# Two-batch cross-attention followed by linear attention and a gated feed-forward

A Trainium2 kernel in raw Bass, and a series of changes to it. Each change is traced through the code, then its result is given.

For each of two batches the tensor queue projects context chunks into K and V units in PSUM banks 2 to 5, and the scalar, vector and pool queues split the results into high and low parts in `k_hi`, `k_lo` and `v_parts`. The sync queue stacks three 32-row K parts per head into one of four `k_slot` buffers, whose rows from `SR` on are set to one. Per head, `scores` and `maxima` find the row maximum, `max_row` puts its negative plus `LIFT` into the rows of `q_stack` from `SR` on, and `scores_t`, `exps`, `lows` and `weighted` form the softmax sums, which `gather` normalises. Counting semaphores order everything, and many buffers share bytes across phases. A tail on the same queues adds the residual, a linear attention and a gated feed-forward.

## The inputs

The reference program's inputs, by name, type and shape:

~~~text
x: float32 [2, 128, 512]
ctx_1024: float32 [2, 2048, 512]
L0_xattn_Wq: float32 [512, 512]
L0_xattn_bq: float32 [512]
L0_xattn_Wk: float32 [512, 512]
L0_xattn_bk: float32 [512]
L0_xattn_Wv: float32 [512, 512]
L0_xattn_bv: float32 [512]
L0_xattn_Wo: float32 [512, 512]
L0_xattn_bo: float32 [512]
L0_attn_W_Q: float32 [512, 512]
L0_attn_W_K: float32 [512, 512]
L0_attn_W_V: float32 [512, 512]
L0_ffn_W_r: float32 [512, 512]
L0_ffn_W_k: float32 [512, 512]
L0_ffn_W_v: float32 [512, 512]
L0_ffn_mu_r: float32 [512]
L0_ffn_mu_k: float32 [512]
~~~

## The kernel

This version passes the check below. Parts that the changes do not touch are left out, as marked.

~~~python
from contextlib import ExitStack
import concourse.bass as bass
from concourse import mybir
F32 = mybir.dt.float32
F32R = mybir.dt.float32r
BF16 = mybir.dt.bfloat16
F16 = mybir.dt.float16
ALU = mybir.AluOpType
ACT = mybir.ActivationFunctionType
AX_X = mybir.AxisListType.X
P = 128
B = 2
LQ = 128
D = 512
KT = D // P
LK = 2048
H = 16
HD = D // H
MT = D // P
HPT = P // HD
CH = 512
NCH = LK // CH
TT = CH // P
NKT = LK // P
UNITS = MT + TT
UB = 2
NSLOT = 4
VC = 3 * HD + 1
SR = 3 * HD
HALF = NKT // 2
FH = HALF * LQ
TG = P // H
NG = LQ // TG
EPS = 1e-5
SCALE = 1.0 / HD ** 0.5
LIFT = 14 * 0.6931471805599453 / SCALE
def perceiver(nc, x, ctx_t, wq, wk, wv, wo, w_q, w_k, w_v, f_r, f_k, f_v, cols, rows, ident, mask, out):
    v_dram = nc.dram_tensor("v_rows", [B, LQ, D], F32, kind="Internal").ap()
    wk_lo_dram = nc.dram_tensor("wk_lo_kept", [P, KT * D], F32, kind="Internal").ap()
    o_dram = nc.dram_tensor("mixed_rows", [B, LQ, D], F32, kind="Internal").ap()
    with ExitStack() as ctx:
        def sem(name):
            return ctx.enter_context(nc.semaphore(name))
        base = (nc.sbuf_base + 31) // 32 * 32
        at = [base]
        def place(name, shape, dt, size=None):
            n = 1
            for s in shape[1:]:
                n *= s
            n *= 2 if dt in (BF16, F16) else 4
            t = nc.alloc_sbuf_tensor_at(name, shape, dt, offset=at[0])
            at[0] += (n + 31) // 32 * 32
            return t
# ... lines 54 to 78 left out
        at[0] = both_end
        q_stack = place("q_stack", [P, H, LQ], F32R)
        qa = place("qa", [P, B, D], F32)
        r1 = place("r1", [P, 2, D], F32)
# ... lines 83 to 85 left out
        colt = place("colt", [P, 4, KT], F32)
        om = place("om", [P, 2, KT], F32)
        stat = place("stat", [P, 2, 6], F32)
        mv = place("mv", [P, 2, 2], F32)
        std = place("std", [P, 2], F32)
        rstd = place("rstd", [P, 2], F32)
        eps = place("eps", [P, 1], F32)
        pm = place("pm", [P, 4], F32)
        m_q = place("m_q", [P, 1], F32)
        rec = place("rec", [P, 4], F32)
        warm = place("warm", [P, 1], F32)
        assert at[0] <= nc.sbuf_top, (at[0], nc.sbuf_top)
        at[0] = v_at
        w_raw = place("w_raw", [P, 2, KT, D], F32)
        wq_sb = place("wq_sb", [P, KT, D], F32)
        x_in = place("x_in", [P, B, D], F32)
        xn0 = place("xn0", [P, B, D], F32)
# ... lines 103 to 151 left out
        ps = ctx.enter_context(nc.psum_tensor("ps", [P, 8, 512], F32))
        in_x, in_wq, in_wk, in_wv = sem("in_x"), sem("in_wq"), sem("in_wk"), sem("in_wv")
        in_small = sem("in_small")
        in_chunk = sem("in_chunk")
        q_stacked = sem("q_stacked")
        k_stacked = [sem(f"k_stacked{i}") for i in range(NSLOT)]
        wk_lo_kept = sem("wk_lo_kept")
        wk_lo_back = sem("wk_lo_back")
        eps_set = sem("eps_set")
        const_set = sem("const_set")
        ones_set = sem("ones_set")
        zeros_set = sem("zeros_set")
        exp_loaded = sem("exp_loaded")
        w_hi_set, w_lo_set = sem("w_hi_set"), sem("w_lo_set")
        ln_stat, ln_std, ln_out, ln_t, ln_tc = sem("ln_stat"), sem("ln_std"), sem("ln_out"), sem("ln_t"), sem("ln_tc")
        q_mm, q_out = sem("q_mm"), sem("q_out")
        q_hi_set, q_lo_set = sem("q_hi_set"), sem("q_lo_set")
        c_hi_set, c_lo_set = sem("c_hi_set"), sem("c_lo_set")
        unit_mm = sem("unit_mm")
        unit_hi = sem("unit_hi")
        unit_lo = sem("unit_lo")
        v_mid, v_low = sem("v_mid"), sem("v_low")
        s_mm, s_max = sem("s_mm"), sem("s_max")
        m_red, m_hi, m_lo, m_mm, m_row = sem("m_red"), sem("m_hi"), sem("m_lo"), sem("m_mm"), sem("m_row")
        st_mm, p_exp, pv_mm = sem("st_mm"), sem("p_exp"), sem("pv_mm")
        p_low = [sem("p_low_first"), sem("p_low_second")]
        a_out, dve_chain = sem("a_out"), sem("dve_chain")
        def k_slot(h):
            return k_stack[:, h % NSLOT, :] if h % NSLOT < 3 else k_stack3[:, :]
        def unit_no(b, c, u):
            return (b * NCH + c) * UNITS + u
        def v_units(n):
            return n // UNITS * TT + max(n % UNITS - MT, 0)
        T = {n: sem("t_" + n) for n in (
            "in_w0 in_w1 in_w2 in_w3 in_w4 in_w5 in_w6 in_x in_rows in_mask xo a a_tr a_tc y x1 std ln xn tr tc qkv mx sub "
            "exp v_sb v_st v_ld soft qt_mm q_tc k_tc g_mm g_m o_mm og o_st o_ld x2 std2 xn2 tr2 zero xp prev mix_k mix_r k_mm r_mm "
            "relu ka gate f_mm f_mul fin out chain pool om").split()}
        block = ctx.enter_context(nc.Block())
        NU = B * NCH * UNITS
        @block.sync
        def _(sp):
            def load_chunk(n):
                if n:
                    sp.wait_ge(c_hi_set, n)
                    sp.wait_ge(c_lo_set, n)
                if n == NCH:
                    sp.wait_ge(st_mm, 2 * (H - NSLOT + 1))
                sp.dma_start(c_raw[:, :, :], ctx_t[n]).then_inc(in_chunk, 16)
            sp.dma_start(w_raw[:, 0, :, :], wk).then_inc(in_wk, 16)
# ... lines 201 to 206 left out
            for b in range(B):
# ... lines 208 to 211 left out
                else:
                    sp.wait_ge(st_mm, 2 * H * b)
                    sp.wait_ge(wk_lo_kept, 16)
                    sp.dma_start(wk_lo[:, :, :].rearrange("p k n -> p (k n)").bitcast(F32), wk_lo_dram).then_inc(wk_lo_back, 16)
# ... lines 216 to 227 left out
                sp.wait_ge(unit_lo, n)
                sp.wait_ge(c_lo_set, (b + 1) * NCH)
                sp.wait_ge(wk_lo_kept, 16)
                for h in range(H):
                    g, m, j = b * H + h, h // HPT, h % HPT
                    if h == 2:
                        sp.wait_ge(unit_mm, (b + 1) * NCH * UNITS)
                    if h >= NSLOT:
                        sp.wait_ge(st_mm, 2 * (g - NSLOT + 1))
                    for r, part in enumerate((k_hi, k_lo, k_hi)):
                        sp.dma_start(k_slot(h)[HD * r:HD * r + HD, :].bitcast(F32),
                                     part[HD * j:HD * j + HD, m, :].bitcast(F32)).then_inc(k_stacked[h % NSLOT], 16)
                if b == B - 1:
                    sp.wait_ge(st_mm, 2 * B * H)
                    sp.dma_start(x_res[:, :, :], x.rearrange("(b p) d -> p b d", p=P)).then_inc(T["in_x"], 16)
                    sp.dma_start(bias_rows[:, :, :], rows).then_inc(T["in_rows"], 16)
                    sp.dma_start(maskt[:, :, :], mask).then_inc(T["in_mask"], 16)
                    for i in range(NSLOT):
                        sp.wait_ge(k_stacked[i], 48 * B * H // NSLOT)
                    for i, (t, w) in enumerate(((wo_sb, wo), (w_q_sb, w_q), (w_k_sb, w_k), (w_v_sb, w_v),
                                                (f_k_sb, f_k), (f_r_sb, f_r), (f_v_sb, f_v))):
# ... lines 249 to 264 left out
        def _(pe):
            def x_transposed():
                pe.wait_ge(in_small, 32)
                for t in range(B):
                    pe.wait_ge(ln_out, t + 1)
                    for kt in range(KT):
                        last = pe.transpose(ps[:, 6 + t, kt * P:kt * P + P], xn0[:, t, kt * P:kt * P + P], id32[:, :])
                    last.then_inc(ln_t, 1)
            def project_q():
                pe.wait_ge(in_wq, 16)
                pe.wait_ge(ln_tc, B)
                for m in range(MT):
                    for kt in range(KT):
                        last = pe.matmul(ps[:, (0, 1, 6, 7)[m], 0:B * LQ], wq_sb[:, kt, m * P:m * P + P],
                                         xn0_t[:, kt, :, :].rearrange("p b q -> p (b q)"), start=kt == 0, stop=kt == KT - 1)
                    last.then_inc(q_mm, 1)
            def project(b, c, u):
# ... lines 282 to 284 left out
                for i, (wh, xh) in enumerate(((0, 0), (0, 1), (1, 0))):
                    if u == 0 and i == 0:
                        pe.wait_ge(c_hi_set, b * NCH + c + 1)
                    if u == 0 and i == 1:
                        pe.wait_ge(c_lo_set, b * NCH + c + 1)
                    if n == 0 or n == MT:
                        pe.wait_ge(w_lo_set if wh else w_hi_set, 1 + (n == MT))
                    if b and c == 0 and u == 0 and wh:
                        pe.wait_ge(wk_lo_back, 16)
                    for kt in range(KT):
                        if u >= MT:
                            tt = u - MT
                            lhs = (c_lo if xh else c_hi)[:, s, kt, tt * P:tt * P + P]
                            rhs = (wv_lo if wh else wv_hi)[:, kt, :]
                        else:
                            lhs = (wk_lo if wh else wk_hi)[:, kt, u * P:u * P + P]
                            rhs = (c_lo if xh else c_hi)[:, s, kt, :]
                        last = pe.matmul(ps[:, UB + n % 4, :], lhs, rhs, start=i == 0 and kt == 0, stop=i == 2 and kt == KT - 1)
                last.then_inc(unit_mm, 1)
            def scores(b, h, pair):
                g = b * H + h
                if pair == 0:
                    pe.wait_ge(k_stacked[h % NSLOT], 48 * (g // NSLOT + 1))
                    if h < NSLOT:
                        pe.wait_ge(ones_set, NSLOT * b + h + 1)
                    if h == 0:
                        pe.wait_ge(zeros_set, b + 1)
                for i in (2 * pair, 2 * pair + 1):
                    s = 4 * g + i
                    if s >= 2:
                        pe.wait_ge(s_max, s - 1)
                    pe.matmul(ps[:, s % 2, :], q_stack[:, h, :], k_slot(h)[:, i * CH:(i + 1) * CH],
                              start=True, stop=True).then_inc(s_mm, 1)
            def max_row(b, h):
                g = b * H + h
                pe.wait_ge(m_lo, g + 1)
                if g:
                    pe.wait_ge(m_row, g)
                pe.matmul(ps[:, 7, 0:P], m_cols[:, g % 2, :], id_r[:, :], start=True, stop=True).then_inc(m_mm, 1)
            def scores_t(b, h, i):
                g = b * H + h
                x_ = 2 * g + i
                if i == 0:
                    pe.wait_ge(m_row, g + 1)
                if x_ >= 2:
                    pe.wait_ge(p_exp, 2 * (x_ - 1))
                for k in range(HALF):
                    kt = i * HALF + k
                    last = pe.matmul(ps[:, 2 + 2 * (x_ % 2) + k // 4, (k % 4) * LQ:(k % 4) * LQ + LQ],
                                     k_slot(h)[:, kt * P:kt * P + P], q_stack[:, h, :], start=True, stop=True)
                last.then_inc(st_mm, 1)
            def weighted(b, h, i):
                g = b * H + h
                x_ = 2 * g + i
                if g % HPT == 0 and i == 0 and g:
                    pe.wait_ge(a_out, g // HPT)
                col = (h % HPT) * VC
                pe.wait_ge(p_low[i], g + 1)
                for k in range(HALF):
                    kt = i * HALF + k
                    pe.matmul(ps[:, 6, col:col + VC], p_hi[:, x_ % 3, k * LQ:k * LQ + LQ],
                              v_parts[:, kt, h, :], start=kt == 0, stop=False)
                    last = pe.matmul(ps[:, 6, col + HD:col + VC], p_lo[:, x_ % 3, k * LQ:k * LQ + LQ],
                                     v_parts[:, kt, h, HD:VC], start=False, stop=kt == NKT - 1)
                last.then_inc(pv_mm, 1)
            for b in range(B):
                for c in range(NCH):
                    for u in range(UNITS):
                        project(b, c, u)
                        if b == 0 and c == 0 and u == MT - 1:
                            x_transposed()
                        if b == 0 and c == 0 and u == MT + 1:
                            project_q()
                        if c == NCH - 1 and u >= MT + 1:
                            if u == MT + 1:
                                pe.wait_ge(q_stacked, 16 * 12 * (b + 1))
                            if u < UNITS - 1:
                                scores(b, 0, u - MT - 1)
                max_row(b, 0)
                scores(b, 1, 0)
                pe.wait_ge(unit_lo, (b + 1) * NCH * UNITS)
                scores_t(b, 0, 0)
                scores(b, 1, 1)
                scores(b, 2, 0)
                scores_t(b, 0, 1)
                max_row(b, 1)
                scores(b, 2, 1)
                max_row(b, 2)
                pe.wait_ge(v_low, (b + 1) * NCH * TT)
                pe.wait_ge(const_set, 1)
                for h in range(1, H):
                    for i in range(2):
                        scores_t(b, h, i)
                        if h + 2 < H:
                            scores(b, h + 2, i)
                        weighted(b, h - 1, i)
                    if h + 2 < H:
                        max_row(b, h + 2)
                for i in range(2):
                    weighted(b, H - 1, i)
            def gemm(o, lhs, rhs):
                for kt in range(KT):
                    last = pe.matmul(o, lhs(kt), rhs(kt), start=kt == 0, stop=kt == KT - 1)
                return last
            def transposes(t, src, done):
                for kt in range(KT):
                    last = pe.transpose(ps[:, t, kt * P:kt * P + P], src[:, t, kt * P:kt * P + P], id32[:, :])
                last.then_inc(done, 1)
# ... lines 393 to 459 left out
        def _(act):
            def chunk_hi(n):
                act.wait_ge(in_chunk, 16 * (n + 1))
                if n % NCH >= 2:
                    act.wait_ge(unit_mm, (n - 1) * UNITS)
                elif n >= NCH:
                    act.wait_ge(st_mm, 2 * (n // NCH * H - NSLOT + 2 + n % NCH))
                act.activation(c_hi[:, n % 2, :, :], c_raw[:, :, :], ACT.Copy).then_inc(c_hi_set, 1)
            def x_std():
                act.wait_ge(eps_set, 1)
                for t in range(B):
                    act.wait_ge(ln_stat, t + 1)
                    act.activation(std[:, t:t + 1], mv[:, t, 1:2], ACT.Sqrt, bias=eps[:, :]).then_inc(ln_std, 1)
            def x_transposed():
                for t in range(B):
                    act.wait_ge(ln_t, t + 1)
                    act.activation(xn0_t[:, :, t, :], ps[:, 6 + t, :].rearrange("p (k q) -> p k q", k=KT), ACT.Copy).then_inc(ln_tc, 1)
            def project_q():
                for m in range(MT):
                    act.wait_ge(q_mm, m + 1)
                    act.activation(qa[:, :, m * P:m * P + P],
                                   ps[:, (0, 1, 6, 7)[m], 0:B * LQ].rearrange("p (b q) -> p b q", b=B),
                                   ACT.Identity, bias=colt[:, 0, m:m + 1]).then_inc(q_out, 1)
                act.wait_ge(q_out, MT)
            def q_high(b):
                if b:
                    act.wait_ge(pv_mm, 2 * H * b)
                act.activation(q_hi[:, :], qa[:, b, :], ACT.Copy).then_inc(q_hi_set, 1)
            def v_middle(n):
                v = v_units(n)
                act.wait_ge(unit_lo, n + 1)
                act.activation(v_parts[:, v % NKT, :, 2 * HD:3 * HD],
                               r1[:, v % 2, :].rearrange("p (h e) -> p h e", h=H), ACT.Copy).then_inc(v_mid, 1)
            def exps(g, i):
                x_ = 2 * g + i
                act.wait_ge(st_mm, x_ + 1)
                src = ps[:, 2 + 2 * (x_ % 2):4 + 2 * (x_ % 2), :].rearrange("p b c -> p (b c)")
                if g:
                    act.wait_ge(p_low[i], g)
                act.activation(p_full[:, x_ % 2, :], src, ACT.Exp, scale=SCALE).then_inc(p_exp, 1)
                if x_ >= 3:
                    act.wait_ge(pv_mm, x_ - 2)
                act.activation(p_hi[:, x_ % 3, :], src, ACT.Exp, scale=SCALE).then_inc(p_exp, 1)
            def max_row(b, h):
                g = b * H + h
                act.wait_ge(m_mm, g + 1)
                act.activation(q_stack[SR:P, h, :], ps[SR:P, 7, 0:LQ], ACT.Copy).then_inc(m_row, 1)
            act.wait_ge(in_wk, 16)
            act.activation(wk_hi[:, :, :], w_raw[:, 0, :, :], ACT.Copy).then_inc(w_hi_set, 1)
            chunk_hi(0)
            act.wait_ge(in_wv, 16)
            act.activation(wv_hi[:, :, :], w_raw[:, 1, :, :], ACT.Copy).then_inc(w_hi_set, 1)
            x_std()
            act.wait_ge(in_small, 32)
            for b in range(B):
                if b:
                    chunk_hi(b * NCH)
                    q_high(b)
                for c in range(NCH):
                    for u in range(UNITS):
                        n = unit_no(b, c, u)
                        if c == NCH - 1 and u == MT:
                            if b:
                                act.wait_ge(exp_loaded, b)
                            act.activation(warm[:, :], eps[:, :], ACT.Exp).then_inc(exp_loaded, 1)
                        act.wait_ge(unit_mm, n + 1)
                        if u >= MT:
                            if n == MT:
                                act.wait_ge(w_lo_set, 2)
                            act.activation(v_parts[:, c * TT + u - MT, :, HD:2 * HD],
                                           ps[:, UB + n % 4, :].rearrange("p (h e) -> p h e", h=H), ACT.Copy).then_inc(unit_hi, 1)
                            if u > MT:
                                v_middle(n - 1)
                            if u == UNITS - 1:
                                v_middle(n)
                        else:
                            act.activation(k_hi[:, u, c * CH:(c + 1) * CH], ps[:, UB + n % 4, :], ACT.Identity,
                                           bias=colt[:, 1, u:u + 1]).then_inc(unit_hi, 1)
                        if b == 0 and c == 0 and u == MT - 1:
                            x_transposed()
                        if b == 0 and c == 0 and u == MT + 1:
                            project_q()
                            q_high(0)
                        if u == 1 and c + 1 < NCH:
                            chunk_hi(b * NCH + c + 1)
                max_row(b, 0)
                exps(b * H, 0)
                exps(b * H, 1)
                max_row(b, 1)
                for h in range(1, H):
                    exps(b * H + h, 0)
                    if h + 1 < H:
                        max_row(b, h + 1)
                    exps(b * H + h, 1)
            for t in range(B):
                act.wait_ge(T["a_tr"], t + 1)
                act.activation(a_tt[:, t, :, :].rearrange("p k q -> p (k q)"), ps[:, t, :], ACT.Copy).then_inc(T["a_tc"], 1)
            for t in range(B):
                act.wait_ge(T["ln"], t + 1)
                act.activation(std[:, t:t + 1], mv[:, t, 1:2], ACT.Sqrt, bias=eps[:, :]).then_inc(T["std"], 1)
            for t in range(B):
                act.wait_ge(T["tr"], t + 1)
                act.activation(xn1_t[:, t, :, :].rearrange("p k q -> p (k q)"), ps[:, t, :], ACT.Copy).then_inc(T["tc"], 1)
            for t in range(B):
                act.wait_ge(T["qkv"], 3 * t + 1)
                act.activation(v_sb[:, t, :], ps[:, 4 + 3 * t, :], ACT.Copy).then_inc(T["v_sb"], 1)
                for i, s_ in enumerate((sk, sq)):
                    act.wait_ge(T["sub"], 2 * t + i + 1)
                    act.activation(s_[:, t, :], s_[:, t, :], ACT.Exp).then_inc(T["exp"], 1)
            for t in range(B):
                for i in range(4):
                    act.wait_ge(T["qt_mm"], 8 * t + 2 * i + 1)
                    act.activation(q_t[:, t, :, 4 * i:4 * i + 4].rearrange("p q h -> p h q"),
                                   ps[0:HD, 2, :].rearrange("p (h q) -> p h q", h=4), ACT.Copy).then_inc(T["q_tc"], 1)
                act.wait_ge(T["o_mm"], t + 1)
                act.activation(og[:, t, :, :].rearrange("p g e -> p (g e)"), ps[:, (4, 7)[t], :], ACT.Copy).then_inc(T["og"], 1)
            for t in range(B):
                act.wait_ge(T["x2"], 2 * t + 2)
                act.activation(std[:, t:t + 1], mv[:, t, 1:2], ACT.Sqrt, bias=eps[:, :]).then_inc(T["std2"], 1)
            act.wait_ge(T["zero"], 1)
            for t in range(B):
                act.wait_ge(T["tr2"], t + 1)
                act.activation(xp_t[:, :, t, 1:LQ + 1], ps[:, t, :].rearrange("p (k q) -> p k q", k=KT), ACT.Copy).then_inc(T["xp"], 1)
            act.wait_ge(T["xp"], B)
            act.wait_ge(T["om"], 1)
            for i in (1, 0):
                for kt in range(KT):
                    act.activation(prev[:, i, kt, :, :], xp_t[:, kt, :, 0:LQ], ACT.Copy, scale=om[:, i, kt:kt + 1]).then_inc(T["prev"], 1)
            for m in range(MT):
                act.wait_ge(T["k_mm"], m + 1)
# ... lines 590 to 594 left out
        def _(dve):
            chain = [0]
            def link(ins):
                chain[0] += 1
                ins.then_inc(dve_chain, 1)
                dve.wait_ge(dve_chain, chain[0])
            dve.memset(eps[:, :], EPS).then_inc(eps_set, 1)
            def chunk_lo(n):
                dve.wait_ge(c_hi_set, n + 1)
                if n // NCH and n % NCH < 2:
                    if n % NCH == 0:
                        dve.wait_ge(p_low[0], H * (n // NCH))
                        dve.wait_ge(p_low[1], H * (n // NCH))
                    else:
                        dve.wait_ge(pv_mm, 2 * H * (n // NCH))
                dve.tensor_tensor(c_lo[:, n % 2, :, :], c_raw[:, :, :], c_hi[:, n % 2, :, :].bitcast(F32),
                                  ALU.subtract).then_inc(c_lo_set, 1)
            def x_norm():
                dve.wait_ge(in_x, 16)
                for t in range(B):
                    link(dve.bn_stats(stat[:, t, :], x_in[:, t, :]))
                    dve.bn_aggr(mv[:, t, :], stat[:, t, :]).then_inc(ln_stat, 1)
                dve.wait_ge(ln_stat, B)
                for t in range(B):
                    dve.wait_ge(ln_std, t + 1)
                    link(dve.reciprocal(rstd[:, t:t + 1], std[:, t:t + 1]))
                    dve.tensor_scalar(xn0[:, t, :], x_in[:, t, :], mv[:, t, 0:1], rstd[:, t:t + 1],
                                      ALU.subtract, ALU.mult).then_inc(ln_out, 1)
                dve.wait_ge(in_small, 32)
                link(dve.tensor_copy(id_r[:, :], id32[:, :]))
            def q_low(b):
                dve.wait_ge(q_hi_set, b + 1)
                dve.tensor_tensor(q_lo[:, :], qa[:, b, :], q_hi[:, :].bitcast(F32), ALU.subtract).then_inc(q_lo_set, 1)
            def maxima(b, h, pair):
                g = b * H + h
                if g and pair == 0:
                    dve.wait_ge(m_lo, g)
                for i in (2 * pair, 2 * pair + 1):
                    dve.wait_ge(s_mm, 4 * g + i + 1)
                    dve.tensor_reduce(pm[:, i:i + 1], ps[:, (4 * g + i) % 2, :], AX_X, ALU.max).then_inc(s_max, 1)
            def maximum(b, h):
                g = b * H + h
                dve.wait_ge(s_max, 4 * g + 4)
                dve.tensor_reduce(m_q[:, :], pm[:, :], AX_X, ALU.max).then_inc(m_red, 1)
                dve.wait_ge(m_red, g + 1)
                if g >= 2:
                    dve.wait_ge(m_mm, g - 1)
                dve.tensor_scalar(m_cols[:, g % 2, SR:SR + 1], m_q[:, :], -1.0, LIFT, ALU.mult, ALU.add).then_inc(m_hi, 1)
                dve.tensor_scalar(pm[:, 0:1], m_q[:, :], -1.0, LIFT, ALU.mult, ALU.add).then_inc(m_hi, 1)
                dve.wait_ge(m_hi, 2 * g + 2)
                dve.tensor_tensor(m_cols[:, g % 2, SR + 1:SR + 2], pm[:, 0:1],
                                  m_cols[:, g % 2, SR:SR + 1].bitcast(F32), ALU.subtract).then_inc(m_lo, 1)
            def lows(b, h):
                x_ = 2 * (b * H + h)
                dve.wait_ge(p_exp, 2 * (x_ + 1))
                if x_ >= 3:
                    dve.wait_ge(pv_mm, x_ - 2)
                dve.tensor_tensor(p_lo[:, x_ % 3, :], p_full[:, 0, :], p_hi[:, x_ % 3, :], ALU.subtract).then_inc(p_low[0], 1)
            def gather(b, m):
                k = b * MT + m
                dve.wait_ge(pv_mm, 2 * HPT * (k + 1))
                acc = ps[:, 6, 0:HPT * VC].rearrange("p (j c) -> p j c", j=HPT)
                dst = qa[:, b, m * P:m * P + P].rearrange("p (j e) -> p j e", j=HPT)
                link(dve.tensor_reduce(dst, acc[:, :, 0:3 * HD].rearrange("p j (c e) -> p j e c", c=3), AX_X, ALU.add))
                link(dve.reciprocal(rec[:, :], acc[:, :, VC - 1]))
                for j in range(HPT):
                    last = dve.tensor_scalar(dst[:, j, :], dst[:, j, :], rec[:, j:j + 1], None, ALU.mult)
                last.then_inc(a_out, 1)
                dve.wait_ge(a_out, k + 1)
            dve.wait_ge(w_hi_set, 1)
            dve.tensor_tensor(wk_lo[:, :, :], w_raw[:, 0, :, :], wk_hi[:, :, :].bitcast(F32), ALU.subtract).then_inc(w_lo_set, 1)
            chunk_lo(0)
            dve.wait_ge(w_hi_set, 2)
            dve.tensor_tensor(wv_lo[:, :, :], w_raw[:, 1, :, :], wv_hi[:, :, :].bitcast(F32), ALU.subtract).then_inc(w_lo_set, 1)
            x_norm()
            for b in range(B):
# ... lines 671 to 674 left out
                for c in range(NCH):
                    for u in range(UNITS):
                        n = unit_no(b, c, u)
                        dve.wait_ge(unit_hi, n + 1)
                        if u >= MT:
                            v = v_units(n)
                            if v >= 2:
                                dve.wait_ge(v_low, v - 1)
                            dve.tensor_tensor(r1[:, v % 2, :].rearrange("p (h e) -> p h e", h=H),
                                              ps[:, UB + n % 4, :].rearrange("p (h e) -> p h e", h=H),
                                              v_parts[:, v % NKT, :, HD:2 * HD], ALU.subtract).then_inc(unit_lo, 1)
                        else:
                            dve.scalar_tensor_tensor(k_lo[:, u, c * CH:(c + 1) * CH], ps[:, UB + n % 4, :], colt[:, 1, u:u + 1],
                                                     k_hi[:, u, c * CH:(c + 1) * CH].bitcast(F32),
                                                     ALU.add, ALU.subtract).then_inc(unit_lo, 1)
                        if b == 0 and c == 0 and u == MT + 1:
                            q_low(0)
                        if u == 1 and c + 1 < NCH:
                            chunk_lo(b * NCH + c + 1)
                        if c == NCH - 1 and MT + 1 <= u < UNITS - 1:
                            if b == 0:
                                dve.wait_ge(const_set, 2)
# ... lines 697 to 701 left out
                maximum(b, 1)
                for h in range(H):
                    if h >= 5 and (h - 5) % HPT == 0:
                        gather(b, (h - 5) // HPT)
                    if h + 2 < H:
                        maxima(b, h + 2, 0)
                    if h + 2 < H:
                        maxima(b, h + 2, 1)
                        maximum(b, h + 2)
                    lows(b, h)
            gather(B - 1, MT - 1)
            dve.wait_ge(T["in_rows"], 16)
            for t in range(B):
                dve.tensor_tensor(a_t[:, t, :], qa[:, t, :], bias_rows[:, 0, :], ALU.add).then_inc(T["a"], 1)
            def layernorm(t, src, dst, stat_done, std_done, out_done):
                link(dve.bn_stats(stat[:, t, :], src[:, t, :]))
                dve.bn_aggr(mv[:, t, :], stat[:, t, :]).then_inc(stat_done, 1)
            def normalise(t, src, dst, std_done, out_done):
                dve.wait_ge(std_done, t + 1)
                link(dve.reciprocal(rstd[:, t:t + 1], std[:, t:t + 1]))
                dve.tensor_scalar(dst[:, t, :], src[:, t, :], mv[:, t, 0:1], rstd[:, t:t + 1],
                                  ALU.subtract, ALU.mult).then_inc(out_done, 1)
            dve.wait_ge(T["xo"], 2)
            for t in range(B):
# ... lines 726 to 731 left out
            def groups(t, i):
                bank = (4 + 3 * t + 1 + i) % 8
                s_ = (sk, sq)[i]
                if i == 0:
                    v = lambda a: a.rearrange("p (h e) -> p e h", h=H)
                    lo, hi = 0, HD
                else:
                    v = lambda a: a.rearrange("p (h e) -> p h e", h=H)
                    lo, hi = HD, HD + H
                return v(ps[:, bank, :]), v(s_[:, t, :]), slice(lo, hi)
            def spread(a, n):
                return a.unsqueeze(2).to_broadcast([P, a.shape[1], n])
            dve.wait_ge(m_mm, B * H)
            for t in range(B):
                for i in range(2):
                    dve.wait_ge(T["qkv"], 3 * t + i + 2)
                    src, dst, c = groups(t, i)
                    link(dve.tensor_reduce(mx[:, t, c], src, AX_X, ALU.max))
                    dve.tensor_tensor(dst, src, spread(mx[:, t, c], src.shape[2]), ALU.subtract).then_inc(T["sub"], 1)
            for t in range(B):
                for i in range(2):
# ... lines 753 to 792 left out
        def _(pool):
            def v_lowest(n):
                v = v_units(n)
                pool.wait_ge(v_mid, v + 1)
                pool.tensor_tensor(v_parts[:, v % NKT, :, 0:HD], r1[:, v % 2, :].rearrange("p (h e) -> p h e", h=H),
                                   v_parts[:, v % NKT, :, 2 * HD:3 * HD], ALU.subtract).then_inc(v_low, 1)
            def ones(b, i):
                pool.memset(k_slot(i)[SR:P, :].bitcast(F32), 1.0).then_inc(ones_set, 1)
                pool.wait_ge(ones_set, NSLOT * b + i + 1)
            for b in range(B):
                for c in range(NCH):
                    if c == 1:
                        if b:
                            pool.wait_ge(st_mm, 2 * H * b)
                        else:
                            pool.wait_ge(T["om"], 1)
                        pool.wait_ge(v_low, v_units(unit_no(b, c, 0)))
                        pool.memset(q_stack[SR:P, :, :].bitcast(F32), 0.0).then_inc(zeros_set, 1)
                        pool.wait_ge(zeros_set, b + 1)
                    for u in range(MT, UNITS):
                        v_lowest(unit_no(b, c, u))
                        if c == NCH - 1 and u < MT + 2:
                            pool.wait_ge(c_lo_set, (b + 1) * NCH)
                            pool.wait_ge(unit_mm, unit_no(b, c, 0))
                            pool.wait_ge(v_low, v_units(unit_no(b, c, u)) + 1)
                            ones(b, u - MT)
                    if b == 0 and c == 0:
                        pool.wait_ge(q_mm, MT)
                        pool.wait_ge(v_low, TT)
                        pool.memset(v_parts[:, :, :, VC - 1], 1.0).then_inc(const_set, 1)
                        pool.memset(m_cols[:, :, :].bitcast(F32), 0.0).then_inc(const_set, 1)
                        pool.wait_ge(in_small, 32)
                        pool.tensor_scalar(om[:, :, :], colt[:, 2:4, :], -1.0, 1.0, ALU.mult, ALU.add).then_inc(T["om"], 1)
                pool.wait_ge(unit_mm, (b + 1) * NCH * UNITS)
                pool.wait_ge(v_low, (b + 1) * NCH * TT)
                pool.wait_ge(wk_lo_kept, 16)
                ones(b, 2)
                ones(b, 3)
                for h in range(H):
                    x_ = 2 * (b * H + h) + 1
                    pool.wait_ge(p_exp, 2 * (x_ + 1))
                    if x_ >= 3:
                        pool.wait_ge(pv_mm, x_ - 2)
                    pool.tensor_tensor(p_lo[:, x_ % 3, :], p_full[:, 1, :], p_hi[:, x_ % 3, :], ALU.subtract).then_inc(p_low[1], 1)
            pool.wait_ge(T["in_x"], 16)
            pool.wait_ge(T["in_rows"], 16)
            for t in range(B):
                pool.tensor_tensor(xo[:, t, :], x_res[:, t, :], bias_rows[:, 1, :], ALU.add).then_inc(T["xo"], 1)
            pool.wait_ge(pv_mm, 2 * B * H)
            pool.memset(xp_t[:, :, :, 0:1], 0.0).then_inc(T["zero"], 1)
def kernel(**inputs):
# ... lines 844 to 847 left out
    def tiles(w):
        return np.ascontiguousarray(w.reshape(KT, P, D).transpose(1, 0, 2))
    def col(v):
        return v.reshape(KT, P).T
    ctx_in = a["ctx_1024"].reshape(B * NCH, CH, KT, P).transpose(0, 3, 2, 1)
    block = np.kron(np.eye(TG, dtype=np.float32), np.ones((H, H), np.float32))
    data = {
# ... lines 855 to 867 left out
    for name, v in data.items():
        v = np.ascontiguousarray(v)
        arrays[f"in_{name}"] = v
        args.append(nc.dram_tensor(f"in_{name}", v.shape, F32, kind="ExternalInput").ap())
    out = nc.dram_tensor("out", [B * LQ, D], F32, kind="ExternalOutput").ap()
# ... lines 873 to 876 left out
~~~

## The check

Each version is built for the chip and then run in the instruction-level simulator with its race detector on. The run must end, and the outputs must be finite and agree with the reference within bounds. A version can fail by a data race (a PSUM bank conflict among them), a semaphore race, a deadlock, NaN or inf, wrong values, a read of memory that it has not written, or a refusal by the build. The simulator fills memory that was never written with NaN and refuses most reads of bytes that still belong to an earlier tile.

## Change 1, to the kernel above

~~~diff
--- before.py
+++ after.py
@@ -305,15 +305,11 @@
                 g = b * H + h
                 if pair == 0:
                     pe.wait_ge(k_stacked[h % NSLOT], 48 * (g // NSLOT + 1))
-                    if h < NSLOT:
-                        pe.wait_ge(ones_set, NSLOT * b + h + 1)
-                    if h == 0:
-                        pe.wait_ge(zeros_set, b + 1)
                 for i in (2 * pair, 2 * pair + 1):
                     s = 4 * g + i
                     if s >= 2:
                         pe.wait_ge(s_max, s - 1)
-                    pe.matmul(ps[:, s % 2, :], q_stack[:, h, :], k_slot(h)[:, i * CH:(i + 1) * CH],
+                    pe.matmul(ps[:, s % 2, :], q_stack[0:SR, h, :], k_slot(h)[0:SR, i * CH:(i + 1) * CH],
                               start=True, stop=True).then_inc(s_mm, 1)
             def max_row(b, h):
                 g = b * H + h
@@ -326,6 +322,8 @@
                 x_ = 2 * g + i
                 if i == 0:
                     pe.wait_ge(m_row, g + 1)
+                    if h < NSLOT:
+                        pe.wait_ge(ones_set, NSLOT * b + h + 1)
                 if x_ >= 2:
                     pe.wait_ge(p_exp, 2 * (x_ - 1))
                 for k in range(HALF):
~~~

The change makes `scores` contract over only rows `0:SR` of `q_stack` and `k_slot`, drops its waits on `zeros_set` and `ones_set`, and makes `scores_t` wait on `ones_set`. Two things are to be checked: whether the zero memset of `q_stack[SR:P]` still completes before `max_row` writes those rows, and whether every first read of `k_slot` rows `SR:P` comes after `ones`.

On the pool queue `pool.memset(q_stack[SR:P, :, :].bitcast(F32), 0.0)` stands at `c == 1` before `pool.wait_ge(zeros_set, b + 1)`, so `v_low` passes 16b+4 only once the memset has completed. The scalar queue issues `max_row(b, 0)` after the last `v_middle`, whose `act.wait_ge(unit_lo, n + 1)` needs 32b+32. The vector subtraction that raises this count first passes `dve.wait_ge(v_low, v - 1)` with v = 16b+15, a count of 16b+14. The memset is therefore finished before `max_row` writes.

`scores` stops at row 95, and the rows it leaves out held zeros times ones. `scores_t` reads all 128 rows, and at `i == 0` of heads 0 to 3 it waits for `ones_set` 4b+h+1. `ones` waits after each memset, so that count covers slots 0 to h. For h of 4 and above, the slot loads rewrite rows 0 to 95 only. The pool's waits ahead of `ones` in batch b are on `v_mid`, `c_lo_set`, `unit_mm`, `wk_lo_kept` and the pool's own counts, in batch 0 also on `q_mm` and `in_small`, and in batch 1 on batch 0's `st_mm`, so the count does not depend on the `scores_t` that awaits it.

Verdict: it passes the check.

Result: the version passed the check.

## Change 2, to the kernel above

This one passes the check and is taken as given; some later changes start from it.

~~~diff
--- before.py
+++ after.py
@@ -173,8 +173,7 @@
         v_mid, v_low = sem("v_mid"), sem("v_low")
         s_mm, s_max = sem("s_mm"), sem("s_max")
         m_red, m_hi, m_lo, m_mm, m_row = sem("m_red"), sem("m_hi"), sem("m_lo"), sem("m_mm"), sem("m_row")
-        st_mm, p_exp, pv_mm = sem("st_mm"), sem("p_exp"), sem("pv_mm")
-        p_low = [sem("p_low_first"), sem("p_low_second")]
+        st_mm, p_exp, p_low, pv_mm = sem("st_mm"), sem("p_exp"), sem("p_low"), sem("pv_mm")
         a_out, dve_chain = sem("a_out"), sem("dve_chain")
         def k_slot(h):
             return k_stack[:, h % NSLOT, :] if h % NSLOT < 3 else k_stack3[:, :]
@@ -339,7 +338,7 @@
                 if g % HPT == 0 and i == 0 and g:
                     pe.wait_ge(a_out, g // HPT)
                 col = (h % HPT) * VC
-                pe.wait_ge(p_low[i], g + 1)
+                pe.wait_ge(p_low, x_ + 1)
                 for k in range(HALF):
                     kt = i * HALF + k
                     pe.matmul(ps[:, 6, col:col + VC], p_hi[:, x_ % 3, k * LQ:k * LQ + LQ],
@@ -494,8 +493,8 @@
                 x_ = 2 * g + i
                 act.wait_ge(st_mm, x_ + 1)
                 src = ps[:, 2 + 2 * (x_ % 2):4 + 2 * (x_ % 2), :].rearrange("p b c -> p (b c)")
-                if g:
-                    act.wait_ge(p_low[i], g)
+                if x_ >= 2:
+                    act.wait_ge(p_low, x_ - 1)
                 act.activation(p_full[:, x_ % 2, :], src, ACT.Exp, scale=SCALE).then_inc(p_exp, 1)
                 if x_ >= 3:
                     act.wait_ge(pv_mm, x_ - 2)
@@ -602,11 +601,7 @@
             def chunk_lo(n):
                 dve.wait_ge(c_hi_set, n + 1)
                 if n // NCH and n % NCH < 2:
-                    if n % NCH == 0:
-                        dve.wait_ge(p_low[0], H * (n // NCH))
-                        dve.wait_ge(p_low[1], H * (n // NCH))
-                    else:
-                        dve.wait_ge(pv_mm, 2 * H * (n // NCH))
+                    dve.wait_ge(p_low if n % NCH == 0 else pv_mm, 2 * H * (n // NCH))
                 dve.tensor_tensor(c_lo[:, n % 2, :, :], c_raw[:, :, :], c_hi[:, n % 2, :, :].bitcast(F32),
                                   ALU.subtract).then_inc(c_lo_set, 1)
             def x_norm():
@@ -644,12 +639,12 @@
                 dve.wait_ge(m_hi, 2 * g + 2)
                 dve.tensor_tensor(m_cols[:, g % 2, SR + 1:SR + 2], pm[:, 0:1],
                                   m_cols[:, g % 2, SR:SR + 1].bitcast(F32), ALU.subtract).then_inc(m_lo, 1)
-            def lows(b, h):
-                x_ = 2 * (b * H + h)
+            def lows(b, h, i):
+                x_ = 2 * (b * H + h) + i
                 dve.wait_ge(p_exp, 2 * (x_ + 1))
                 if x_ >= 3:
                     dve.wait_ge(pv_mm, x_ - 2)
-                dve.tensor_tensor(p_lo[:, x_ % 3, :], p_full[:, 0, :], p_hi[:, x_ % 3, :], ALU.subtract).then_inc(p_low[0], 1)
+                dve.tensor_tensor(p_lo[:, x_ % 3, :], p_full[:, x_ % 2, :], p_hi[:, x_ % 3, :], ALU.subtract).then_inc(p_low, 1)
             def gather(b, m):
                 k = b * MT + m
                 dve.wait_ge(pv_mm, 2 * HPT * (k + 1))
@@ -705,10 +700,13 @@
                         gather(b, (h - 5) // HPT)
                     if h + 2 < H:
                         maxima(b, h + 2, 0)
+                    if h:
+                        lows(b, h - 1, 1)
                     if h + 2 < H:
                         maxima(b, h + 2, 1)
                         maximum(b, h + 2)
-                    lows(b, h)
+                    lows(b, h, 0)
+                lows(b, H - 1, 1)
             gather(B - 1, MT - 1)
             dve.wait_ge(T["in_rows"], 16)
             for t in range(B):
@@ -828,12 +826,6 @@
                 pool.wait_ge(wk_lo_kept, 16)
                 ones(b, 2)
                 ones(b, 3)
-                for h in range(H):
-                    x_ = 2 * (b * H + h) + 1
-                    pool.wait_ge(p_exp, 2 * (x_ + 1))
-                    if x_ >= 3:
-                        pool.wait_ge(pv_mm, x_ - 2)
-                    pool.tensor_tensor(p_lo[:, x_ % 3, :], p_full[:, 1, :], p_hi[:, x_ % 3, :], ALU.subtract).then_inc(p_low[1], 1)
             pool.wait_ge(T["in_x"], 16)
             pool.wait_ge(T["in_rows"], 16)
             for t in range(B):
~~~

## Change 3, on top of change 2

~~~diff
--- before.py
+++ after.py
@@ -27,6 +27,7 @@
 NSLOT = 4
 VC = 3 * HD + 1
 SR = 3 * HD
+SM = SR + 2
 HALF = NKT // 2
 FH = HALF * LQ
 TG = P // H
@@ -93,7 +94,6 @@
         pm = place("pm", [P, 4], F32)
         m_q = place("m_q", [P, 1], F32)
         rec = place("rec", [P, 4], F32)
-        warm = place("warm", [P, 1], F32)
         assert at[0] <= nc.sbuf_top, (at[0], nc.sbuf_top)
         at[0] = v_at
         w_raw = place("w_raw", [P, 2, KT, D], F32)
@@ -160,8 +160,6 @@
         eps_set = sem("eps_set")
         const_set = sem("const_set")
         ones_set = sem("ones_set")
-        zeros_set = sem("zeros_set")
-        exp_loaded = sem("exp_loaded")
         w_hi_set, w_lo_set = sem("w_hi_set"), sem("w_lo_set")
         ln_stat, ln_std, ln_out, ln_t, ln_tc = sem("ln_stat"), sem("ln_std"), sem("ln_out"), sem("ln_t"), sem("ln_tc")
         q_mm, q_out = sem("q_mm"), sem("q_out")
@@ -304,15 +302,11 @@
                 g = b * H + h
                 if pair == 0:
                     pe.wait_ge(k_stacked[h % NSLOT], 48 * (g // NSLOT + 1))
-                    if h < NSLOT:
-                        pe.wait_ge(ones_set, NSLOT * b + h + 1)
-                    if h == 0:
-                        pe.wait_ge(zeros_set, b + 1)
                 for i in (2 * pair, 2 * pair + 1):
                     s = 4 * g + i
                     if s >= 2:
                         pe.wait_ge(s_max, s - 1)
-                    pe.matmul(ps[:, s % 2, :], q_stack[:, h, :], k_slot(h)[:, i * CH:(i + 1) * CH],
+                    pe.matmul(ps[:, s % 2, :], q_stack[0:SR, h, :], k_slot(h)[0:SR, i * CH:(i + 1) * CH],
                               start=True, stop=True).then_inc(s_mm, 1)
             def max_row(b, h):
                 g = b * H + h
@@ -325,12 +319,14 @@
                 x_ = 2 * g + i
                 if i == 0:
                     pe.wait_ge(m_row, g + 1)
+                    if h < NSLOT:
+                        pe.wait_ge(ones_set, NSLOT * b + h + 1)
                 if x_ >= 2:
                     pe.wait_ge(p_exp, 2 * (x_ - 1))
                 for k in range(HALF):
                     kt = i * HALF + k
                     last = pe.matmul(ps[:, 2 + 2 * (x_ % 2) + k // 4, (k % 4) * LQ:(k % 4) * LQ + LQ],
-                                     k_slot(h)[:, kt * P:kt * P + P], q_stack[:, h, :], start=True, stop=True)
+                                     k_slot(h)[0:SM, kt * P:kt * P + P], q_stack[0:SM, h, :], start=True, stop=True)
                 last.then_inc(st_mm, 1)
             def weighted(b, h, i):
                 g = b * H + h
@@ -502,7 +498,7 @@
             def max_row(b, h):
                 g = b * H + h
                 act.wait_ge(m_mm, g + 1)
-                act.activation(q_stack[SR:P, h, :], ps[SR:P, 7, 0:LQ], ACT.Copy).then_inc(m_row, 1)
+                act.activation(q_stack[SR:SM, h, :], ps[SR:SM, 7, 0:LQ], ACT.Copy).then_inc(m_row, 1)
             act.wait_ge(in_wk, 16)
             act.activation(wk_hi[:, :, :], w_raw[:, 0, :, :], ACT.Copy).then_inc(w_hi_set, 1)
             chunk_hi(0)
@@ -517,10 +513,6 @@
                 for c in range(NCH):
                     for u in range(UNITS):
                         n = unit_no(b, c, u)
-                        if c == NCH - 1 and u == MT:
-                            if b:
-                                act.wait_ge(exp_loaded, b)
-                            act.activation(warm[:, :], eps[:, :], ACT.Exp).then_inc(exp_loaded, 1)
                         act.wait_ge(unit_mm, n + 1)
                         if u >= MT:
                             if n == MT:
@@ -542,12 +534,10 @@
                         if u == 1 and c + 1 < NCH:
                             chunk_hi(b * NCH + c + 1)
                 max_row(b, 0)
-                exps(b * H, 0)
-                exps(b * H, 1)
                 max_row(b, 1)
-                for h in range(1, H):
+                for h in range(H):
                     exps(b * H + h, 0)
-                    if h + 1 < H:
+                    if 2 <= h + 1 < H:
                         max_row(b, h + 1)
                     exps(b * H + h, 1)
             for t in range(B):
@@ -794,26 +784,10 @@
                 pool.wait_ge(v_mid, v + 1)
                 pool.tensor_tensor(v_parts[:, v % NKT, :, 0:HD], r1[:, v % 2, :].rearrange("p (h e) -> p h e", h=H),
                                    v_parts[:, v % NKT, :, 2 * HD:3 * HD], ALU.subtract).then_inc(v_low, 1)
-            def ones(b, i):
-                pool.memset(k_slot(i)[SR:P, :].bitcast(F32), 1.0).then_inc(ones_set, 1)
-                pool.wait_ge(ones_set, NSLOT * b + i + 1)
             for b in range(B):
                 for c in range(NCH):
-                    if c == 1:
-                        if b:
-                            pool.wait_ge(st_mm, 2 * H * b)
-                        else:
-                            pool.wait_ge(T["om"], 1)
-                        pool.wait_ge(v_low, v_units(unit_no(b, c, 0)))
-                        pool.memset(q_stack[SR:P, :, :].bitcast(F32), 0.0).then_inc(zeros_set, 1)
-                        pool.wait_ge(zeros_set, b + 1)
                     for u in range(MT, UNITS):
                         v_lowest(unit_no(b, c, u))
-                        if c == NCH - 1 and u < MT + 2:
-                            pool.wait_ge(c_lo_set, (b + 1) * NCH)
-                            pool.wait_ge(unit_mm, unit_no(b, c, 0))
-                            pool.wait_ge(v_low, v_units(unit_no(b, c, u)) + 1)
-                            ones(b, u - MT)
                     if b == 0 and c == 0:
                         pool.wait_ge(q_mm, MT)
                         pool.wait_ge(v_low, TT)
@@ -824,8 +798,10 @@
                 pool.wait_ge(unit_mm, (b + 1) * NCH * UNITS)
                 pool.wait_ge(v_low, (b + 1) * NCH * TT)
                 pool.wait_ge(wk_lo_kept, 16)
-                ones(b, 2)
-                ones(b, 3)
+                for i in range(NSLOT):
+                    if b or i:
+                        pool.wait_ge(ones_set, NSLOT * b + i)
+                    pool.memset(k_slot(i)[SR:SM, :].bitcast(F32), 1.0).then_inc(ones_set, 1)
             pool.wait_ge(T["in_x"], 16)
             pool.wait_ge(T["in_rows"], 16)
             for t in range(B):
~~~

The change limits `scores` to `SR` rows and `scores_t` to `SM`, removes the zero memset and warm-up `Exp`, moves the ones memsets later, and puts `max_row(b, 1)` before the first `exps`. Two things are to be checked: whether those memsets are ordered against all other users of the `k_slot` bytes, and whether `max_row(b, 1)` can complete before any `exps` of its batch.

The reuse waits show what the slots share: reloading `c_raw` needs `st_mm` 26, `chunk_hi` needs 28 and 30, and reloading `wk_lo` needs 32, the last `scores_t` of slots 0 to 3. The memsets follow `unit_mm` 32(b+1). This ends every `project` read of `c_hi` and `wk_lo`, and `project` passed `c_lo_set` 4(b+1), so `c_raw` is read out. `wk_lo_kept` ends the store. In batch 1 `unit_mm` 33 needs `wk_lo_back`, loaded after `st_mm` 32, so batch 0's readers are done. Slot loads write rows 0 to 95, the memsets rows 96 and 97, and for heads 0 to 3 `scores_t` reads `0:SM` after `ones_set` 4b+h+1. The memsets are ordered.

Ahead of `max_row(b, 1)` the tensor queue runs both `scores_t` of head 0. Their `p_exp` waits are absent in batch 0 and are 62 and 64 in batch 1, all from batch 0. `m_row` 16b+1 comes from `max_row(b, 0)`, first on the scalar queue after the batch's units, and `m_lo` 16b+2 from `maximum(b, 1)`, ahead of the vector loop with `lows`. The new wait on `ones_set` 4b+1 rests on `unit_mm`, `v_low` and `wk_lo_kept`, and `scores(b, 2, 0)` on head 1's maxima, none of them behind an `exps` of the batch. `m_mm` reaches 16b+2 without an `exps` of the batch.

Verdict: it passes the check.

Result: the version passed the check.

## Change 4, on top of change 2

~~~diff
--- before.py
+++ after.py
@@ -312,7 +312,7 @@
                     s = 4 * g + i
                     if s >= 2:
                         pe.wait_ge(s_max, s - 1)
-                    pe.matmul(ps[:, s % 2, :], q_stack[:, h, :], k_slot(h)[:, i * CH:(i + 1) * CH],
+                    pe.matmul(ps[:, s % 2, :], q_stack[0:SR, h, :], k_slot(h)[0:SR, i * CH:(i + 1) * CH],
                               start=True, stop=True).then_inc(s_mm, 1)
             def max_row(b, h):
                 g = b * H + h
@@ -325,6 +325,8 @@
                 x_ = 2 * g + i
                 if i == 0:
                     pe.wait_ge(m_row, g + 1)
+                    if h < NSLOT:
+                        pe.wait_ge(ones_set, NSLOT * b + h + 1)
                 if x_ >= 2:
                     pe.wait_ge(p_exp, 2 * (x_ - 1))
                 for k in range(HALF):
~~~

The change makes `scores` contract over only rows `0:SR` of `q_stack` and `k_slot`, and adds a wait on `ones_set` to `scores_t` while keeping the existing waits in `scores`. Two things are to be checked: whether rows `SR:P` contributed nothing to the maxima taken from `scores`, and whether the count awaited in `scores_t` is always reached without depending on that `scores_t`.

Rows `SR:P` of `q_stack` are zeroed by the pool memset behind `zeros_set`, and `scores(b, 0, 0)` still awaits it. For head h the scalar `max_row` overwrites them after `m_mm` g+1. That matmul needs `m_lo` g+1, and `maximum` starts from `dve.wait_ge(s_max, 4 * g + 4)`, after all four `scores` matmuls of the head. Those matmuls therefore met zeros against ones, products of zero. With rows `0:SR` the sums in banks 0 and 1 are the same, and `maxima` reads the same values. The 96 rows are the three 32-row loads that `k_stacked` counts as 48.

The new wait asks for `ones_set` 4b+h+1. `scores(b, h, 0)` awaits the same count earlier on the same queue: heads 0 to 2 before the main loop, head 3 in its h = 1 iteration, ahead of `scores_t(b, 3, 0)`. The pool's waits before `ones` in batch b are on `v_mid`, `c_lo_set`, `unit_mm`, `wk_lo_kept` and the pool's own counts, in batch 0 also on `q_mm` and `in_small`, and in batch 1 on `st_mm` 2·H·b, which counts batch 0. The count is reached without that `scores_t`.

Verdict: it passes the check.

Result: the version passed the check.

## Change 5, on top of change 3

~~~diff
--- before.py
+++ after.py
@@ -326,7 +326,7 @@
                 for k in range(HALF):
                     kt = i * HALF + k
                     last = pe.matmul(ps[:, 2 + 2 * (x_ % 2) + k // 4, (k % 4) * LQ:(k % 4) * LQ + LQ],
-                                     k_slot(h)[0:SM, kt * P:kt * P + P], q_stack[0:SM, h, :], start=True, stop=True)
+                                     k_slot(h)[:, kt * P:kt * P + P], q_stack[:, h, :], start=True, stop=True)
                 last.then_inc(st_mm, 1)
             def weighted(b, h, i):
                 g = b * H + h
@@ -357,22 +357,18 @@
                                 scores(b, 0, u - MT - 1)
                 max_row(b, 0)
                 scores(b, 1, 0)
+                scores(b, 1, 1)
+                max_row(b, 1)
                 pe.wait_ge(unit_lo, (b + 1) * NCH * UNITS)
-                scores_t(b, 0, 0)
-                scores(b, 1, 1)
-                scores(b, 2, 0)
-                scores_t(b, 0, 1)
-                max_row(b, 1)
-                scores(b, 2, 1)
-                max_row(b, 2)
                 pe.wait_ge(v_low, (b + 1) * NCH * TT)
                 pe.wait_ge(const_set, 1)
-                for h in range(1, H):
+                for h in range(H):
                     for i in range(2):
                         scores_t(b, h, i)
                         if h + 2 < H:
                             scores(b, h + 2, i)
-                        weighted(b, h - 1, i)
+                        if h:
+                            weighted(b, h - 1, i)
                     if h + 2 < H:
                         max_row(b, h + 2)
                 for i in range(2):
~~~

The change makes `scores_t` contract over all partitions of `k_slot` and `q_stack` again, and folds the first head's `scores_t` calls into the main tensor-queue loop. Two things are to be checked: whether the new order leaves no circular wait with `max_row`, `exps` and `maxima`, and whether rows `SM:P` of both operands hold written values whose products add zero.

The tensor queue now issues `scores(b, 1, 1)` and `max_row(b, 1)` ahead of `scores_t(b, 0, 0)`. `max_row(b, 1)` needs `m_lo` 16b+2, raised before the vector loop with `lows`, and `m_row` 16b+1 from `max_row(b, 0)`. The scalar queue runs both `max_row` before any `exps`, and `maxima(b, 2, 0)` follows `scores(b, 2, 0)`, which stands behind the first `scores_t`. No wait closes on itself.

The operands decide. Slot 0 gets rows 0 to 95 from the three loads `HD * r:HD * r + HD` and rows 96 and 97 from the memset of `k_slot(i)[SR:SM, :]`. The wait `st_mm` 26 before `c_raw` is reloaded, the last `scores_t` on slot 0, shows that the two share bytes. Rows 98 to 127 still belong to `c_raw`'s last context chunk when `scores_t(0, 0, 0)` reads `k_slot(h)[:, kt * P:kt * P + P]`, so that read is refused.

A second fault sits in the same matmul: `max_row` writes `q_stack[SR:SM, h, :]`, two rows, so rows 98 to 127 carry no zeros. The refused read ends the run before that could show in the outputs.

Verdict: it reads memory that it has not written, or goes out of bounds.

Result: the version read memory that it had not written, or went out of bounds.

~~~text
RuntimeError: Attempt to read data for sbuf tensor k_stack_61 (id: 18) accessed memory that's potentially conflicting with
  - c_raw_56 (line 52, 
~~~

## Change 6, on top of change 2

~~~diff
--- before.py
+++ after.py
@@ -361,22 +361,18 @@
                                 scores(b, 0, u - MT - 1)
                 max_row(b, 0)
                 scores(b, 1, 0)
+                scores(b, 1, 1)
+                max_row(b, 1)
                 pe.wait_ge(unit_lo, (b + 1) * NCH * UNITS)
-                scores_t(b, 0, 0)
-                scores(b, 1, 1)
-                scores(b, 2, 0)
-                scores_t(b, 0, 1)
-                max_row(b, 1)
-                scores(b, 2, 1)
-                max_row(b, 2)
                 pe.wait_ge(v_low, (b + 1) * NCH * TT)
                 pe.wait_ge(const_set, 1)
-                for h in range(1, H):
+                for h in range(H):
                     for i in range(2):
                         scores_t(b, h, i)
                         if h + 2 < H:
                             scores(b, h + 2, i)
-                        weighted(b, h - 1, i)
+                        if h:
+                            weighted(b, h - 1, i)
                     if h + 2 < H:
                         max_row(b, h + 2)
                 for i in range(2):
~~~

The change issues `scores(b, 1, 1)` and `max_row(b, 1)` before the first `scores_t` on the tensor queue, and folds the first head into the main loop. Two things are to be checked: whether the new order leaves no circular wait with the scalar queue, where `max_row(b, 1)` follows two `exps`, and whether the earlier `v_low` wait can be met before any `scores_t` of that batch.

`max_row(b, 1)` on the tensor queue needs `m_lo` 16b+2, from `maximum(b, 1)` before the vector loop, and `m_row` 16b+1, from `max_row(b, 0)`, first on the scalar queue after the batch's units. The scalar `max_row(b, 1)` stands behind `exps` of x_ = 32b and 32b+1, which need `st_mm` 32b+2. The tensor queue first asks for its `m_row` 16b+2 at `max_row(b, 2)`, after both `scores_t` of head 0. Ahead of that `max_row`, `scores(b, 2, 0)` needs head 1's maxima and `scores(b, 2, 1)` needs `maxima(b, 2, 0)`, ahead of `lows(b, 0, 0)`. `if h:` leaves the first `weighted` to h = 1. There is no circle.

`v_low` 16(b+1) is raised by `v_lowest`, which waits on `v_mid` from `v_middle`, all ahead of `max_row(b, 0)` on the scalar queue. The pool's other waits before it in the batch are `st_mm` 32b, `q_mm` 4, `in_small`, `c_lo_set`, `unit_mm` 32b+24 and the pool's own counts, `T["om"]` among them, none raised by this batch's `scores_t`. `scores(b, 1, 1)` writes banks 0 and 1 only, and the `unit_lo` wait still guards banks 2 to 5.

Verdict: it passes the check.

Result: the version passed the check.
